# A change to a kernel

A Trainium2 kernel in Tile for eight cores. Each change is traced through the code before it is run; then its result is given, and at the end why.

## The inputs

From the reference program:

~~~python
kernel_name = 'mk_prb_d1_jaxref_r8_249ffe'
~~~

The reference program's inputs, by name, type and shape, before any split over the cores:

~~~text
L0_attn_u: bfloat16 [2, 2048, 128]
L0_attn_in_proj_w: bfloat16 [642, 128]
L0_attn_conv_w: bfloat16 [384, 1, 4]
L0_attn_conv_b: bfloat16 [384]
L0_attn_dt_bias: bfloat16 [2]
L0_attn_A_log: bfloat16 [2]
L0_attn_D_param: bfloat16 [2]
L0_attn_norm_w: bfloat16 [256]
L0_attn_out_proj_w: bfloat16 [128, 256]
L0_ffn_gate_w: bfloat16 [8, 128]
L0_ffn_w1: bfloat16 [8, 341, 128]
L0_ffn_w2: bfloat16 [8, 341, 128]
L0_ffn_w3: bfloat16 [8, 128, 341]
~~~

## The kernel

This version passes the check below.

~~~python
import contextlib
import numpy as np
import concourse.bass as bass
from concourse import mybir
BF = mybir.dt.bfloat16
F32 = mybir.dt.float32
ACT = mybir.ActivationFunctionType
ALU = mybir.AluOpType
ALL = ("core_a", "core_b", "hbm")
GROUPS = [list(range(8))]
M3 = (113, 113, 115)
BUFS = {"m": 2, "h1": 2, "h2": 2, "acc0": 1, "acc1": 1}
def input_shard_spec():
    return {
        "L0_ffn_w1": (ALL, None, None),
        "L0_ffn_w2": (ALL, None, None),
        "L0_ffn_w3": (ALL, None, None),
    }
def core_table():
    t = np.zeros((8, 128, 8), np.float32)
    for r in range(8):
        j = r % 4
        t[r, :, 0] = 1.0 if j > 0 else 0.0
        t[r, :, 1] = 1.0 if j > 0 else 0.0
        t[r, :, 2] = 1.0 if j > 1 else 0.0
        t[r, :, 3] = 1.0 if j > 2 else 0.0
        t[r, :, 4] = 1.0 - t[r, :, 2]
        t[r, :, 5] = 1.0 - t[r, :, 3]
    return t
def kernel(tc, ins, outs):
    nc = tc.nc
    pe, dve, act, pool, sp = nc.tensor, nc.vector, nc.scalar, nc.gpsimd, nc.sync
    u = ins["L0_attn_u"].rearrange("b l d -> (b l) d")
    ins = {k: (v[tuple(slice(None) for _ in v.shape)]) for k, v in ins.items()}
    win = ins["L0_attn_in_proj_w"]
    pid = nc.partition_id()
    table = nc.inline_tensor(core_table(), name="core_table")
    AP = bass.AP
    with (
        tc.sbuf_pool(name="sb", bufs=1) as sb,
        tc.sbuf_pool(name="rot", bufs=3) as rot,
        tc.psum_pool(name="ps", bufs=1) as ps,
        contextlib.ExitStack() as stack,
    ):
        walls = [sb.tile([128, 8, 2 * m + 128], BF, name=f"wall{j}") for j, m in enumerate(M3)]
        sall = sb.tile([128, 8, 130], BF, name="sall")
        bigs = [sb.tile([128, 8, 256], BF, name=f"big{h}") for h in range(2)]
        cc = stack.enter_context(tc.collective(replica_groups=GROUPS, shared_outs=[t[:] for t in (*walls, sall, *bigs)], sems=6))
        ET = mybir.EngineType
        stack.enter_context(tc.manual_schedule(engines={ET.Activation, ET.Pool, ET.PE, ET.DVE}))
        incs = []
        def send(k, dst, src):
            incs.append(cc.remote_dma_broadcast_einops(dst[:], src, remote_sem=cc.sems[k], repeat="R p f -> S p R f"))
        def arrived(k, dst):
            cc.wait_inc(cc.sems[k], incs[k], acquire=[dst[:]])
        def bank(name, tag="m"):
            return ps.tile([128, 512], F32, name=name, tag=tag, bufs=BUFS[tag])
        def bankb(name, tag="m"):
            return ps.tile([128, 1024], BF, name=name, tag=tag, bufs=BUFS[tag])
        def bcast_row(ap1d, n):
            return ap1d.unsqueeze(0).broadcast_to([128, n])
        alog = sb.tile([128, 2], BF, name="alog")
        act.dma_start(out=alog[:], in_=bcast_row(ins["L0_attn_A_log"], 2))
        wx = sb.tile([128, 3, 128], BF, name="wx")
        act.dma_start(out=wx[:], in_=win[256:640, :].rearrange("(p j) c -> p j c", j=3))
        cw = sb.tile([128, 3, 4], BF, name="cw")
        act.dma_start(out=cw[:], in_=ins["L0_attn_conv_w"].rearrange("(p j) o k -> p j (o k)", j=3))
        us = sb.tile([128, 5, 128], BF, name="us")
        pool.memset(us[:, 4, :], 0.0)
        onesb = sb.tile([128, 512], BF, name="onesb")
        dve.memset(onesb[:], 1.0)
        sp.dma_start(out=us[:, 0:4, :].rearrange("p (h j) c -> p h (j c)", h=2), in_=u[bass.ds(pid * 512, 512), :].rearrange("(h p j) c -> p h (j c)", h=2, j=2))
        sp.dma_start(out=us[0:3, 4, :], in_=u[bass.ds(((pid + 7) % 8) * 512 + 509, 3), :])
        tab = sb.tile([128, 8], F32, name="tab")
        sp.dma_start(out=tab[:], in_=table[bass.ds(pid, 1), :, :].rearrange("o p k -> p (o k)"))
        dg = sb.tile([10, 128], BF, name="dg")
        pool.dma_start(out=dg[0:2, :], in_=win[640:642, :])
        pool.dma_start(out=dg[2:10, :], in_=ins["L0_ffn_gate_w"][:, :])
        wz = sb.tile([128, 2, 128], BF, name="wz")
        sp.dma_start(out=wz[:], in_=win[0:256, :].rearrange("(p j) c -> p j c", j=2))
        w1n = sb.tile([115, 3, 128], BF, name="w1n")
        w2n = sb.tile([115, 3, 128], BF, name="w2n")
        w3n = sb.tile([128, 341], BF, name="w3n")
        for dst, src in ((w1n, ins["L0_ffn_w1"]), (w2n, ins["L0_ffn_w2"])):
            win3 = AP(tensor=src.tensor, offset=src.offset, ap=[[128, 115], [113 * 128, 3], [1, 128]])
            sp.dma_start(out=dst[:], in_=win3)
        sp.dma_start(out=w3n[:], in_=ins["L0_ffn_w3"][0, :, :])
        dtb = sb.tile([1, 2], BF, name="dtb")
        sp.dma_start(out=dtb[:], in_=ins["L0_attn_dt_bias"].unsqueeze(0))
        cbr = sb.tile([1, 384], BF, name="cbr")
        sp.dma_start(out=cbr[:], in_=ins["L0_attn_conv_b"].unsqueeze(0))
        dpar = sb.tile([128, 2], BF, name="dpar")
        sp.dma_start(out=dpar[:], in_=bcast_row(ins["L0_attn_D_param"], 2))
        cbc = sb.tile([128, 1], BF, name="cbc")
        for h in range(2):
            sp.dma_start(out=cbc[h * 64:(h + 1) * 64, :], in_=ins["L0_attn_conv_b"][320:384].unsqueeze(1))
        wo = sb.tile([128, 256], BF, name="wo")
        sp.dma_start(out=wo[:], in_=ins["L0_attn_out_proj_w"][:, :])
        nw = sb.tile([128, 2], BF, name="nw")
        sp.dma_start(out=nw[:], in_=ins["L0_attn_norm_w"].rearrange("(h p) -> p h", p=128))
        onesf = sb.tile([128, 128], F32, name="onesf")
        dve.memset(onesf[:], 1.0)
        epst = sb.tile([128, 1], F32, name="epst")
        dve.memset(epst[:], 1e-5)
        identb = sb.tile([128, 128], BF, name="identb")
        pool.affine_select(out=identb[:], in_=onesb[:, 0:128], pattern=[[1, 128]], compare_op=ALU.is_equal, fill=0.0, base=0, channel_multiplier=-1)
        wk = sb.tile([128, 3, 4, 128], BF, name="wk")
        def scale_taps(eng, j):
            eng.tensor_tensor(out=wk[:, j], in0=wx[:, j, :].unsqueeze(1).broadcast_to([128, 4, 128]), in1=cw[:, j, :].unsqueeze(2).broadcast_to([128, 4, 128]), op=ALU.mult)
        identf = sb.tile([128, 128], F32, name="identf")
        pool.affine_select(out=identf[:], in_=onesf[:], pattern=[[1, 128]], compare_op=ALU.is_equal, fill=0.0, base=0, channel_multiplier=-1)
        scale_taps(pool, 1)
        scale_taps(pool, 2)
        upf = sb.tile([128, 128], F32, name="upf")
        pool.affine_select(out=upf[:], in_=onesf[:], pattern=[[1, 128]], compare_op=ALU.is_ge, fill=0.0, base=0, channel_multiplier=-1)
        wss = [sb.tile([128, 2 * m + 128], BF, name=f"ws{j}") for j, m in enumerate(M3)]
        for j, m in enumerate(M3):
            pool.memset(wss[j][96:128, 2 * m:2 * m + 128], 0.0)
        warm = bank("warm")
        def warmup(n):
            for _ in range(n):
                pe.matmul(warm[:], lhsT=onesb[:, 0:128], rhs=onesb[:], start=True, stop=True)
        warmup(7)
        aneg = sb.tile([128, 2], F32, name="aneg")
        act.activation(out=aneg[:], in_=alog[:], func=ACT.Exp)
        st6 = sb.tile([128, 5, 6], F32, name="st6")
        mv = sb.tile([128, 5, 2], F32, name="mv")
        for i in range(5):
            dve.bn_stats(st6[:, i, :], us[:, i, :])
            dve.bn_aggr(mv[:, i, :], st6[:, i, :])
        rstd = sb.tile([128, 5], F32, name="rstd")
        act.activation(out=rstd[:], in_=mv[:, :, 1], func=ACT.Sqrt, bias=epst[:])
        dve.tensor_scalar(out=aneg[:], in0=aneg[:], scalar1=-1.0, scalar2=None, op0=ALU.mult)
        dve.reciprocal(out=rstd[:], in_=rstd[:])
        dve.tensor_tensor(out=rstd[:, 4:5], in0=rstd[:, 4:5], in1=tab[:, 0:1], op=ALU.mult)
        xn = sb.tile([128, 5, 128], BF, name="xn")
        for i in (4, 0, 1, 2, 3):
            dve.tensor_scalar(out=xn[:, i, :], in0=us[:, i, :], scalar1=mv[:, i, 0:1], scalar2=rstd[:, i:i + 1], op0=ALU.subtract, op1=ALU.mult)
        scale_taps(dve, 0)
        ptu = bankb("ptu")
        for i in range(4):
            pe.transpose(ptu[:, i * 128:(i + 1) * 128], us[:, i, :], identb[:])
        ptz = bankb("ptz", "acc0")
        wzT = sb.tile([128, 256], BF, name="wzT")
        dgT = sb.tile([128, 10], BF, name="dgT")
        for j in range(2):
            pe.transpose(ptz[:, j * 128:(j + 1) * 128], wz[:, j, :], identb[:])
        pe.transpose(ptz[:, 256:266], dg[:, :], identb[0:10, 0:10])
        act.copy(dgT[:], ptz[:, 256:266])
        uT = sb.tile([128, 512], BF, name="uT")
        act.copy(uT[:], ptu[:, 0:512])
        warmup(3)
        ptx = bankb("ptx", "h2")
        pe.transpose(ptx[:, 512:516], xn[0:4, 4, :], identb[0:4, 0:4])
        for i in range(4):
            pe.transpose(ptx[:, i * 128:(i + 1) * 128], xn[:, i, :], identb[:])
        xT = sb.tile([128, 516], BF, name="xT")
        def xpart(eng, h):
            o = xT[:, 4 + h * 256:260 + h * 256].rearrange("c (p j) -> c j p", j=2)
            i = ptx[:, h * 256:(h + 1) * 256].rearrange("c (j p) -> c j p", j=2)
            act.copy(o, i) if eng is act else eng.tensor_copy(o, i)
        dve.tensor_copy(xT[:, 1:4], ptx[:, 512:515])
        xpart(dve, 0)
        xpart(act, 1)
        wT = sb.tile([128, 4, 384], BF, name="wT")
        for hf in range(2):
            pt = bankb("ptw", "h1")
            for kk in range(2):
                for j in range(3):
                    o = kk * 384 + j * 128
                    pe.transpose(pt[:, o:o + 128], wk[:, j, hf * 2 + kk, :], identb[:])
            o = wT[:, hf * 2:hf * 2 + 2, :].rearrange("c k (p j) -> c k j p", j=3)
            i = pt[:, 0:768].rearrange("c (k j p) -> c k j p", k=2, j=3)
            if hf:
                act.copy(o, i)
            else:
                dve.tensor_copy(o, i)
        pdt = bank("pdt", "acc1")
        pdv = pdt[:, 0:8].rearrange("p (i h) -> p i h", h=2)
        pe.matmul(pdv, lhsT=onesb[0:1, 0:128], rhs=dtb[:].unsqueeze(1).broadcast_to([1, 4, 2]), start=True, stop=False, skip_group_check=True)
        for i in range(4):
            pe.matmul(pdv[:, i, :], lhsT=xT[:, 4 + i * 128:132 + i * 128], rhs=dgT[:, 0:2], start=False, stop=True, skip_group_check=True)
        dt = sb.tile([128, 2, 4], F32, name="dt")
        act.activation(out=dt[:], in_=pdv.rearrange("p i h -> p h i"), func=ACT.Softplus)
        dtA = sb.tile([128, 2, 4], F32, name="dtA")
        dve.tensor_tensor(out=dtA[:], in0=dt[:], in1=aneg[:].unsqueeze(2).broadcast_to([128, 2, 4]), op=ALU.mult)
        pxs = {}
        def conv_xb(i):
            px = pxs[i] = bank("px", "h1" if i < 2 else "h2")
            for k in range(4):
                pe.matmul(px[:, 0:320], lhsT=xT[:, i * 128 + k + 1:i * 128 + k + 129], rhs=wT[:, k, 0:320], start=(k == 0), stop=False)
            pe.matmul(px[:, 0:320], lhsT=onesb[0:1, 0:128], rhs=cbr[:, 0:320], start=False, stop=True)
        for j in range(3):
            m = M3[j]
            pt = ps.tile([128, 384], BF, name=f"ptf{j}", tag="m", bufs=2)
            pe.transpose(pt[:, 0:m], w1n[0:m, j, :], identb[0:m, 0:m])
            pe.transpose(pt[:, 128:128 + m], w2n[0:m, j, :], identb[0:m, 0:m])
            pe.transpose(pt[0:m, 256:384], w3n[:, j * 113:j * 113 + m], identb[:])
            if j == 0:
                conv_xb(0)
            src = pt[:, 0:256].rearrange("p (a b) -> p a b", a=2)[:, :, 0:m]
            dve.tensor_copy(wss[j][:, 0:2 * m].rearrange("p (a b) -> p a b", a=2), src)
            dve.tensor_copy(wss[j][0:m, 2 * m:2 * m + 128], pt[0:m, 256:384])
            send(j, walls[j], wss[j][:])
        pcum = bank("pcum", "acc1")
        pe.matmul(pcum[:, 0:8], lhsT=upf[:], rhs=dtA[:].rearrange("p h i -> p (h i)"), start=True, stop=True)
        cum = sb.tile([128, 2, 4], F32, name="cum")
        dve.tensor_copy(cum[:], pcum[:, 0:8].rearrange("p (h i) -> p h i", h=2))
        pg = bank("pg", "acc1")
        pgv = pg[:, 0:32].rearrange("p (i e) -> p i e", i=4)
        for i in range(4):
            pe.matmul(pgv[:, i, :], lhsT=uT[:, i * 128:(i + 1) * 128], rhs=dgT[:, 2:10], start=True, stop=True)
        pe.matmul(pg[:, 32:40], lhsT=onesb[:, 0:128], rhs=dgT[:, 2:10], start=True, stop=True)
        gs = sb.tile([128, 8], F32, name="gs")
        dve.tensor_copy(gs[:], pg[:, 32:40])
        lg = sb.tile([128, 4, 8], F32, name="lg")
        dve.tensor_tensor(out=lg[:], in0=gs[:].unsqueeze(1).broadcast_to([128, 4, 8]), in1=mv[:, 0:4, 0].unsqueeze(2).broadcast_to([128, 4, 8]), op=ALU.mult)
        dve.tensor_tensor(out=lg[:], in0=pgv, in1=lg[:], op=ALU.subtract)
        dve.tensor_tensor(out=lg[:], in0=lg[:], in1=rstd[:, 0:4].unsqueeze(2).broadcast_to([128, 4, 8]), op=ALU.mult)
        m8 = sb.tile([128, 4, 8], F32, name="m8")
        for i in range(4):
            dve.max(out=m8[:, i, :], in_=lg[:, i, :])
        ed = sb.tile([128, 4], F32, name="ed")
        dve.tensor_tensor(out=ed[:], in0=m8[:, :, 1], in1=m8[:, :, 0], op=ALU.subtract)
        act.activation(out=ed[:], in_=ed[:], func=ACT.Exp)
        L = sb.tile([128, 2, 4, 128], BF, name="L")
        Ld = sb.tile([128, 2, 4, 128], BF, name="Ld")
        Ec = sb.tile([128, 4, 128], F32, name="Ec")
        for h in range(2):
            pr = bank("pr")
            prv = pr[:].rearrange("p (i t) -> p i t", i=4)
            for i in range(4):
                pe.matmul(prv[:, i, :], lhsT=cum[:, h, i:i + 1].broadcast_to([128, 128]), rhs=identf[:], start=True, stop=True)
            ag = rot.tile([128, 4, 128], F32, name="ag", tag="ag", bufs=2)
            dve.tensor_tensor(out=ag[:], in0=prv, in1=cum[:, h, :].unsqueeze(2).broadcast_to([128, 4, 128]), op=ALU.subtract)
            act.activation(out=Ec[h * 64:(h + 1) * 64], in_=prv[h * 64:(h + 1) * 64], func=ACT.Exp)
            act.activation(out=L[:, h], in_=ag[:], func=ACT.Exp)
        iota = sb.tile([128, 8], F32, name="iota")
        pool.iota(iota[:], pattern=[[1, 8]], base=0, channel_multiplier=0, allow_small_or_imprecise_dtypes=True)
        c2w = sb.tile([128, 4, 2, 64], BF, name="c2w")
        for a in range(2):
            pool.tensor_copy(c2w[:, :, a, :], wT[:, :, 320:384])
        cbf = sb.tile([128, 1], F32, name="cbf")
        pool.tensor_copy(cbf[:], cbc[:])
        DI = sb.tile([128, 2, 128], BF, name="DI")
        for h in range(2):
            pool.tensor_tensor(out=DI[:, h, :], in0=identb[:], in1=dpar[:, h:h + 1].broadcast_to([128, 128]), op=ALU.mult)
        nw16 = sb.tile([128, 2], F32, name="nw16")
        pool.tensor_scalar(out=nw16[:], in0=nw[:], scalar1=16.0, scalar2=None, op0=ALU.mult)
        for h in range(2):
            pool.affine_select(out=L[:, h], in_=L[:, h], pattern=[[0, 4], [1, 128]], compare_op=ALU.is_ge, fill=0.0, base=0, channel_multiplier=-1)
            pool.tensor_tensor(out=Ld[:, h], in0=L[:, h], in1=dt[:, h, :].unsqueeze(2).broadcast_to([128, 4, 128]), op=ALU.mult)
        arrived(0, walls[0])
        ix = sb.tile([128, 4, 8], mybir.dt.uint32, name="ix")
        for i in range(4):
            dve.max_index(out=ix[:, i, :], in_max=m8[:, i, :], in_values=lg[:, i, :])
        ixf = sb.tile([128, 4, 2], F32, name="ixf")
        dve.tensor_copy(ixf[:], ix[:, :, 0:2])
        oh = sb.tile([128, 2, 4, 8], F32, name="oh")
        for k in range(2):
            dve.tensor_tensor(out=oh[:, k], in0=iota[:].unsqueeze(1).broadcast_to([128, 4, 8]), in1=ixf[:, :, k].unsqueeze(2).broadcast_to([128, 4, 8]), op=ALU.is_equal)
        tw = sb.tile([128, 2, 4], F32, name="tw")
        dve.tensor_scalar(out=tw[:, 1], in0=ed[:], scalar1=1.0, scalar2=None, op0=ALU.add)
        dve.reciprocal(out=tw[:, 0], in_=tw[:, 1])
        dve.tensor_tensor(out=tw[:, 1], in0=ed[:], in1=tw[:, 0], op=ALU.mult)
        for k in range(2):
            dve.tensor_tensor(out=oh[:, k], in0=oh[:, k], in1=tw[:, k].unsqueeze(2).broadcast_to([128, 4, 8]), op=ALU.mult)
        route = sb.tile([128, 4, 8], BF, name="route")
        dve.tensor_tensor(out=route[:], in0=oh[:, 0], in1=oh[:, 1], op=ALU.add)
        conv_xb(1)
        ptr = bankb("ptr")
        for i in range(4):
            pe.transpose(ptr[0:8, i * 128:(i + 1) * 128], route[:, i, :], identb[:])
        rT = sb.tile([8, 512], BF, name="rT")
        for h in range(2):
            dve.tensor_copy(rT[:, h * 256:(h + 1) * 256].rearrange("c (p j) -> c j p", j=2), ptr[0:8, h * 256:(h + 1) * 256].rearrange("c (j p) -> c j p", j=2))
        Rb = sb.tile([128, 8, 512], BF, name="Rb")
        for e in range(8):
            sp.dma_start(out=Rb[:, e, :], in_=rT[e:e + 1, :].unsqueeze(1).broadcast_to([1, 128, 512]))
        conv_xb(2)
        conv_xb(3)
        pc = bank("pc", "acc1")
        for k in range(4):
            pe.matmul(pc[:], lhsT=c2w[:, k].rearrange("p a b -> p (a b)"), rhs=xT[:, k + 1:k + 513], start=(k == 0), stop=(k == 3))
        act.copy(wzT[:].rearrange("c (p j) -> c j p", j=2), ptz[:, 0:256].rearrange("c (j p) -> c j p", j=2))
        xB = sb.tile([128, 4, 320], BF, name="xB")
        for i in range(4):
            act.activation(out=xB[:, i, :], in_=pxs[i][:, 0:320], func=ACT.Silu)
        C2 = sb.tile([128, 512], BF, name="C2")
        act.activation(out=C2[:], in_=pc[:], func=ACT.Silu, bias=cbf[:])
        sz = sb.tile([128, 2, 512], BF, name="sz")
        def gate_z(h):
            pz = bank("pz")
            pe.matmul(pz[:], lhsT=wzT[:, h * 128:(h + 1) * 128], rhs=xT[:, 4:516], start=True, stop=True)
            act.activation(out=sz[:, h, :], in_=pz[:], func=ACT.Silu)
        xrT = sb.tile([128, 8, 512], BF, name="xrT")
        units = [(hf, j, q) for hf in range(2) for j in range(3) for q in range(4)]
        accs = [None, None]
        live = {}
        def first(n):
            hf, j, q = units[n]
            m, wv = M3[j], walls[j]
            p1 = bank("p1", "h1")
            for e2 in range(2):
                pe.matmul(p1[0:m, e2 * 256:(e2 + 1) * 256], lhsT=wv[:, 2 * q + e2, 0:m], rhs=xT[:, 4 + hf * 256:260 + hf * 256], start=True, stop=True)
            s1 = rot.tile([128, 512], BF, name="s1", tag="s1", bufs=6)
            act.activation(out=s1[0:m, :], in_=p1[0:m, :], func=ACT.Silu)
            live[n] = s1
        def second(n):
            hf, j, q = units[n]
            m, wv = M3[j], walls[j]
            p2 = bank("p2", "h2")
            for e2 in range(2):
                pe.matmul(p2[0:m, e2 * 256:(e2 + 1) * 256], lhsT=wv[:, 2 * q + e2, m:2 * m], rhs=xrT[:, 2 * q + e2, hf * 256:(hf + 1) * 256], start=True, stop=True)
            a = rot.tile([128, 512], BF, name="a", tag="a", bufs=4)
            dve.tensor_tensor(out=a[0:m, :], in0=live[n][0:m, :], in1=p2[0:m, :], op=ALU.mult)
            live[n] = a
        def third(n):
            hf, j, q = units[n]
            m, wv = M3[j], walls[j]
            if accs[hf] is None:
                accs[hf] = ps.tile([128, 2, 128], F32, name="acc", tag=f"acc{hf}", bufs=1)
            av = live.pop(n)[:].rearrange("p (e t j) -> p e j t", e=2, j=2)
            for e2 in range(2):
                for jj in range(2):
                    pe.matmul(accs[hf][:, jj, :], lhsT=av[0:m, e2, jj, :], rhs=wv[0:m, 2 * q + e2, 2 * m:2 * m + 128],
                              start=(j == 0 and q == 0 and e2 == 0 and jj == 0), stop=(j == 2 and q == 3 and e2 == 1), skip_group_check=True)
        o = outs[0].rearrange("b l d -> (b l) d").rearrange("(r h p j) c -> h p r (j c)", r=8, h=2, j=2)
        def finish_half(hf):
            res = sb.tile([128, 2, 128], BF, name=f"res{hf}")
            dve.tensor_tensor(out=res[:], in0=t1[:, 2 * hf:2 * hf + 2], in1=accs[hf][:], op=ALU.add)
            send(4 + hf, bigs[hf], res[:].rearrange("p j c -> p (j c)"))
        def store_half(hf):
            arrived(4 + hf, bigs[hf])
            for q in range(2):
                sp.dma_start(out=o[hf][:, 4 * q:4 * q + 4, :], in_=bigs[hf][:, 4 * q:4 * q + 4, :])
        BT = sb.tile([64, 512], BF, name="BT")
        Bw = sb.tile([128, 4, 2, 64], BF, name="Bw")
        Mt = sb.tile([128, 2, 4, 128], BF, name="Mt")
        R = sb.tile([128, 3, 128], F32, name="R")
        pay = sb.tile([128, 130], BF, name="pay")
        pp = sb.tile([128, 3], F32, name="pp")
        CE = sb.tile([128, 512], BF, name="CE")
        sel = sb.tile([128, 3, 130], BF, name="sel")
        cf = sb.tile([128, 4], F32, name="cf")
        sin = sb.tile([128, 128], F32, name="sin")
        stot = sb.tile([128, 4, 128], BF, name="stot")
        yg = sb.tile([128, 2, 512], BF, name="yg")
        sq = sb.tile([128, 2, 512], BF, name="sq")
        woT = sb.tile([128, 2, 128], BF, name="woT")
        rr = sb.tile([128, 4], F32, name="rr")
        rsx = sb.tile([128, 4], F32, name="rsx")
        rsg = sb.tile([128, 4], mybir.dt.int32, name="rsg")
        rst = sb.tile([128, 4], F32, name="rst")
        t1 = sb.tile([128, 4, 128], F32, name="t1")
        held = {}
        def bt():
            ptb = bankb("ptb")
            for i in range(4):
                pe.transpose(ptb[0:64, i * 128:(i + 1) * 128], xB[:, i, 256:320], identb[:])
            dve.tensor_copy(BT[:], ptb[0:64, 0:512])
        def weighted_b():
            for h in range(2):
                pool.tensor_tensor(out=Bw[:, :, h, :], in0=xB[:, :, 256:320], in1=Ld[:, h, :, 127].unsqueeze(2).broadcast_to([128, 4, 64]), op=ALU.mult)
        def decays():
            dve.tensor_copy(pp[:, 0:1], Ec[:, 0, 127:128])
            for i in range(1, 3):
                dve.tensor_tensor(out=pp[:, i:i + 1], in0=pp[:, i - 1:i], in1=Ec[:, i, 127:128], op=ALU.mult)
            dve.tensor_tensor(out=pay[:, 128:130].bitcast(F32), in0=pp[:, 2:3], in1=Ec[:, 3, 127:128], op=ALU.mult)
        def states():
            psS = bank("psS")
            for i in range(4):
                for h in range(2):
                    pe.matmul(psS[h * 64:(h + 1) * 64, i * 128:(i + 1) * 128], lhsT=Bw[:, i, h, :], rhs=xB[:, i, h * 128:(h + 1) * 128], start=True, stop=True)
            dve.tensor_copy(R[:, 0, :], psS[:, 0:128])
            for i in range(1, 4):
                dst = R[:, i, :] if i < 3 else pay[:, 0:128]
                dve.scalar_tensor_tensor(out=dst, in0=R[:, i - 1, :], scalar=Ec[:, i, 127:128], in1=psS[:, i * 128:(i + 1) * 128], op0=ALU.mult, op1=ALU.add)
            send(3, sall, pay[:])
        def gram():
            pgm = held["pgm"] = bank("pgm")
            for i in range(4):
                pe.matmul(pgm[:, i * 128:(i + 1) * 128], lhsT=BT[:, i * 128:(i + 1) * 128], rhs=C2[0:64, i * 128:(i + 1) * 128], start=True, stop=True)
        def mix(h):
            dve.tensor_tensor(out=Mt[:, h], in0=Ld[:, h], in1=held["pgm"][:].rearrange("p (i t) -> p i t", i=4), op=ALU.mult)
            pool.tensor_tensor(out=Mt[:, h], in0=Mt[:, h], in1=DI[:, h, :].unsqueeze(1).broadcast_to([128, 4, 128]), op=ALU.add)
        def carry_in():
            arrived(3, sall)
            dve.tensor_copy(sel[:], sall[:, bass.ds((pid // 4) * 4, 3), :])
            selD = sel[:, :, 128:130].bitcast(F32)
            dve.tensor_scalar(out=cf[:, 3:4], in0=selD[:, 1, :], scalar1=tab[:, 2:3], scalar2=tab[:, 4:5], op0=ALU.mult, op1=ALU.add)
            dve.tensor_scalar(out=cf[:, 2:3], in0=selD[:, 2, :], scalar1=tab[:, 3:4], scalar2=tab[:, 5:6], op0=ALU.mult, op1=ALU.add)
            dve.tensor_scalar(out=cf[:, 1:2], in0=cf[:, 2:3], scalar1=tab[:, 2:3], scalar2=None, op0=ALU.mult)
            dve.tensor_scalar(out=cf[:, 0:1], in0=cf[:, 2:3], scalar1=cf[:, 3:4], scalar2=tab[:, 1:2], op0=ALU.mult, op1=ALU.mult)
        def carry_mix():
            dve.tensor_scalar(out=sin[:], in0=sel[:, 0, 0:128], scalar1=cf[:, 0:1], scalar2=None, op0=ALU.mult)
            dve.scalar_tensor_tensor(out=sin[:], in0=sel[:, 1, 0:128], scalar=cf[:, 1:2], in1=sin[:], op0=ALU.mult, op1=ALU.add)
            dve.scalar_tensor_tensor(out=sin[:], in0=sel[:, 2, 0:128], scalar=tab[:, 3:4], in1=sin[:], op0=ALU.mult, op1=ALU.add)
        def chunk_states():
            dve.tensor_copy(stot[:, 0, :], sin[:])
            for i in range(1, 4):
                dve.scalar_tensor_tensor(out=stot[:, i, :], in0=sin[:], scalar=pp[:, i - 1:i], in1=R[:, i - 1, :], op0=ALU.mult, op1=ALU.add)
        def outputs(h):
            py = bank("py")
            hs = slice(h * 64, (h + 1) * 64)
            for i in range(4):
                d = py[:, i * 128:(i + 1) * 128]
                pe.matmul(d, lhsT=xB[:, i, h * 128:(h + 1) * 128], rhs=Mt[:, h, i, :], start=True, stop=False)
                pe.matmul(d, lhsT=stot[hs, i, :], rhs=CE[hs, i * 128:(i + 1) * 128], start=False, stop=True)
            dve.tensor_tensor(out=yg[:, h, :], in0=py[:], in1=sz[:, h, :], op=ALU.mult)
            pool.tensor_tensor(out=sq[:, h, :], in0=yg[:, h, :], in1=yg[:, h, :], op=ALU.mult)
        def out_weights():
            pto = bankb("pto")
            for h in range(2):
                pe.transpose(pto[:, h * 128:(h + 1) * 128], wo[:, h * 128:(h + 1) * 128], identb[:])
            for h in range(2):
                dve.tensor_scalar(out=woT[:, h, :], in0=pto[:, h * 128:(h + 1) * 128], scalar1=nw16[:, h:h + 1], scalar2=None, op0=ALU.mult)
        def square_sums():
            pss = held["pss"] = bank("pss")
            sqv = sq[:].rearrange("p h (q t j) -> p h q j t", q=2, j=2)
            for i in range(4):
                for h in range(2):
                    pe.matmul(pss[:, i:i + 1], lhsT=sqv[:, h, i // 2, i % 2, :], rhs=onesb[:, 0:1], start=(h == 0), stop=(h == 1))
            dve.tensor_scalar(out=rsx[:], in0=pss[:, 0:4], scalar1=256e-5, scalar2=None, op0=ALU.add)
            dve.tensor_scalar(out=rsg[:], in0=rsx[:].bitcast(mybir.dt.int32), scalar1=1, scalar2=None, op0=ALU.logical_shift_right)
            dve.tensor_scalar(out=rr[:].bitcast(mybir.dt.int32), in0=rsg[:], scalar1=-1.0, scalar2=float(0x5F3759DF), op0=ALU.mult, op1=ALU.add)
        def newton(k):
            if k == 0:
                dve.tensor_tensor(out=rst[:], in0=rr[:], in1=rr[:], op=ALU.mult)
            elif k == 1:
                dve.scalar_tensor_tensor(out=rst[:], in0=rst[:], scalar=-0.5, in1=rsx[:], op0=ALU.mult, op1=ALU.mult)
            else:
                dve.scalar_tensor_tensor(out=rr[:], in0=rst[:], scalar=1.5, in1=rr[:], op0=ALU.add, op1=ALU.mult)
        def project():
            pm = held["pm"] = bank("pm")
            ygv = yg[:].rearrange("p h (q t j) -> p h q j t", q=2, j=2)
            for i in range(4):
                for h in range(2):
                    pe.matmul(pm[:, i * 128:(i + 1) * 128], lhsT=ygv[:, h, i // 2, i % 2, :], rhs=woT[:, h, :], start=(h == 0), stop=(h == 1))
        def residual(hf):
            for i in range(2 * hf, 2 * hf + 2):
                dve.scalar_tensor_tensor(out=t1[:, i, :], in0=held["pm"][:, i * 128:(i + 1) * 128], scalar=rr[:, i:i + 1], in1=us[:, i, :], op0=ALU.mult, op1=ALU.add)
        def scaled(*es):
            for e in es:
                dve.tensor_tensor(out=xrT[:, e, :], in0=xT[:, 4:516], in1=Rb[:, e, :], op=ALU.mult)
        weighted_b()
        gate_z(0)
        bt()
        gate_z(1)
        decays()
        states()
        gram()
        mix(0)
        first(0)
        scaled(0, 1)
        first(1)
        mix(1)
        pool.tensor_tensor(out=CE[:], in0=C2[:], in1=Ec[:].rearrange("p i t -> p (i t)"), op=ALU.mult)
        first(2)
        scaled(2, 3)
        second(0)
        first(3)
        scaled(4, 5)
        second(1)
        scaled(6, 7)
        arrived(1, walls[1])
        arrived(2, walls[2])
        plan = {
            2: [out_weights],
            3: [carry_in],
            4: [carry_mix],
            5: [chunk_states],
            6: [lambda: outputs(0)],
            7: [lambda: outputs(1)],
            9: [square_sums, project],
            15: [lambda: residual(0), lambda: finish_half(0)],
            16: [lambda: residual(1)],
            19: [lambda: store_half(0)],
        }
        for i in range(9):
            plan.setdefault(10 + i // 2, []).append(lambda i=i: newton(i % 3))
        AHEAD = 4
        for n in range(24):
            if n + AHEAD < 24:
                first(n + AHEAD)
            third(n)
            for f in plan.get(n, ()):
                f()
            if n + 2 < 24:
                second(n + 2)
        finish_half(1)
        store_half(1)
~~~

## The check

Each version is built for the chip and then run in the instruction-level simulator with its race detector on. The run must end, and the outputs must be finite and agree with the reference within bounds. A version can fail by a data race, a semaphore race, a deadlock, NaN or inf, wrong values, a read of memory that it has not written, or a refusal by the build. The simulator fills memory that was never written with NaN and refuses most reads of bytes that still belong to an earlier tile. Tile gives a tile its slot at its first write; tiles of one tag take their slots in the order in which the code first writes them, while other ready work may be reordered; a deadlock over slots is found when the kernel is built.

## Change 1, to the kernel above

~~~diff
--- before.py
+++ after.py
@@ -77,7 +77,6 @@
         pool.dma_start(out=dg[0:2, :], in_=win[640:642, :])
         pool.dma_start(out=dg[2:10, :], in_=ins["L0_ffn_gate_w"][:, :])
         wz = sb.tile([128, 2, 128], BF, name="wz")
-        sp.dma_start(out=wz[:], in_=win[0:256, :].rearrange("(p j) c -> p j c", j=2))
         w1n = sb.tile([115, 3, 128], BF, name="w1n")
         w2n = sb.tile([115, 3, 128], BF, name="w2n")
         w3n = sb.tile([128, 341], BF, name="w3n")
@@ -89,6 +88,7 @@
         sp.dma_start(out=dtb[:], in_=ins["L0_attn_dt_bias"].unsqueeze(0))
         cbr = sb.tile([1, 384], BF, name="cbr")
         sp.dma_start(out=cbr[:], in_=ins["L0_attn_conv_b"].unsqueeze(0))
+        sp.dma_start(out=wz[:], in_=win[0:256, :].rearrange("(p j) c -> p j c", j=2))
         dpar = sb.tile([128, 2], BF, name="dpar")
         sp.dma_start(out=dpar[:], in_=bcast_row(ins["L0_attn_D_param"], 2))
         cbc = sb.tile([128, 1], BF, name="cbc")
@@ -107,17 +107,17 @@
         wk = sb.tile([128, 3, 4, 128], BF, name="wk")
         def scale_taps(eng, j):
             eng.tensor_tensor(out=wk[:, j], in0=wx[:, j, :].unsqueeze(1).broadcast_to([128, 4, 128]), in1=cw[:, j, :].unsqueeze(2).broadcast_to([128, 4, 128]), op=ALU.mult)
+        for j in range(3):
+            scale_taps(pool, j)
         identf = sb.tile([128, 128], F32, name="identf")
         pool.affine_select(out=identf[:], in_=onesf[:], pattern=[[1, 128]], compare_op=ALU.is_equal, fill=0.0, base=0, channel_multiplier=-1)
-        scale_taps(pool, 1)
-        scale_taps(pool, 2)
         upf = sb.tile([128, 128], F32, name="upf")
         pool.affine_select(out=upf[:], in_=onesf[:], pattern=[[1, 128]], compare_op=ALU.is_ge, fill=0.0, base=0, channel_multiplier=-1)
         wss = [sb.tile([128, 2 * m + 128], BF, name=f"ws{j}") for j, m in enumerate(M3)]
         for j, m in enumerate(M3):
             pool.memset(wss[j][96:128, 2 * m:2 * m + 128], 0.0)
-        warm = bank("warm")
         def warmup(n):
+            warm = bank("warm", "acc0")
             for _ in range(n):
                 pe.matmul(warm[:], lhsT=onesb[:, 0:128], rhs=onesb[:], start=True, stop=True)
         warmup(7)
@@ -127,41 +127,41 @@
         mv = sb.tile([128, 5, 2], F32, name="mv")
         for i in range(5):
             dve.bn_stats(st6[:, i, :], us[:, i, :])
+        for i in range(5):
             dve.bn_aggr(mv[:, i, :], st6[:, i, :])
         rstd = sb.tile([128, 5], F32, name="rstd")
         act.activation(out=rstd[:], in_=mv[:, :, 1], func=ACT.Sqrt, bias=epst[:])
         dve.tensor_scalar(out=aneg[:], in0=aneg[:], scalar1=-1.0, scalar2=None, op0=ALU.mult)
+        unused = sb.tile([128, 1], F32, name="unused")
+        act.activation(out=unused[:], in_=epst[:], func=ACT.Softplus)
         dve.reciprocal(out=rstd[:], in_=rstd[:])
         dve.tensor_tensor(out=rstd[:, 4:5], in0=rstd[:, 4:5], in1=tab[:, 0:1], op=ALU.mult)
         xn = sb.tile([128, 5, 128], BF, name="xn")
         for i in (4, 0, 1, 2, 3):
             dve.tensor_scalar(out=xn[:, i, :], in0=us[:, i, :], scalar1=mv[:, i, 0:1], scalar2=rstd[:, i:i + 1], op0=ALU.subtract, op1=ALU.mult)
-        scale_taps(dve, 0)
         ptu = bankb("ptu")
         for i in range(4):
             pe.transpose(ptu[:, i * 128:(i + 1) * 128], us[:, i, :], identb[:])
-        ptz = bankb("ptz", "acc0")
-        wzT = sb.tile([128, 256], BF, name="wzT")
+        ptd = bankb("ptd", "acc1")
+        pe.transpose(ptd[:, 0:10], dg[:, :], identb[0:10, 0:10])
         dgT = sb.tile([128, 10], BF, name="dgT")
-        for j in range(2):
-            pe.transpose(ptz[:, j * 128:(j + 1) * 128], wz[:, j, :], identb[:])
-        pe.transpose(ptz[:, 256:266], dg[:, :], identb[0:10, 0:10])
-        act.copy(dgT[:], ptz[:, 256:266])
-        uT = sb.tile([128, 512], BF, name="uT")
-        act.copy(uT[:], ptu[:, 0:512])
+        act.copy(dgT[:], ptd[:, 0:10])
         warmup(3)
-        ptx = bankb("ptx", "h2")
-        pe.transpose(ptx[:, 512:516], xn[0:4, 4, :], identb[0:4, 0:4])
-        for i in range(4):
-            pe.transpose(ptx[:, i * 128:(i + 1) * 128], xn[:, i, :], identb[:])
-        xT = sb.tile([128, 516], BF, name="xT")
-        def xpart(eng, h):
-            o = xT[:, 4 + h * 256:260 + h * 256].rearrange("c (p j) -> c j p", j=2)
-            i = ptx[:, h * 256:(h + 1) * 256].rearrange("c (j p) -> c j p", j=2)
-            act.copy(o, i) if eng is act else eng.tensor_copy(o, i)
-        dve.tensor_copy(xT[:, 1:4], ptx[:, 512:515])
-        xpart(dve, 0)
-        xpart(act, 1)
+        ptfs = []
+        def expert_T(j):
+            m = M3[j]
+            pt = ps.tile([128, 384], BF, name=f"ptf{j}", tag="h2" if j else "m", bufs=2)
+            pe.transpose(pt[:, 0:m], w1n[0:m, j, :], identb[0:m, 0:m])
+            pe.transpose(pt[:, 128:128 + m], w2n[0:m, j, :], identb[0:m, 0:m])
+            pe.transpose(pt[0:m, 256:384], w3n[:, j * 113:j * 113 + m], identb[:])
+            src = pt[:, 0:256].rearrange("p (a b) -> p a b", a=2)[:, :, 0:m]
+            act.copy(wss[j][:, 0:2 * m].rearrange("p (a b) -> p a b", a=2), src)
+            act.copy(wss[j][0:m, 2 * m:2 * m + 128], pt[0:m, 256:384])
+            send(j, walls[j], wss[j][:])
+        expert_T(0)
+        warmup(1)
+        expert_T(1)
+        warmup(1)
         wT = sb.tile([128, 4, 384], BF, name="wT")
         for hf in range(2):
             pt = bankb("ptw", "h1")
@@ -171,10 +171,15 @@
                     pe.transpose(pt[:, o:o + 128], wk[:, j, hf * 2 + kk, :], identb[:])
             o = wT[:, hf * 2:hf * 2 + 2, :].rearrange("c k (p j) -> c k j p", j=3)
             i = pt[:, 0:768].rearrange("c (k j p) -> c k j p", k=2, j=3)
-            if hf:
-                act.copy(o, i)
-            else:
-                dve.tensor_copy(o, i)
+            dve.tensor_copy(o, i)
+        ptx = bankb("ptx", "acc0")
+        pe.transpose(ptx[:, 512:516], xn[0:4, 4, :], identb[0:4, 0:4])
+        for i in range(4):
+            pe.transpose(ptx[:, i * 128:(i + 1) * 128], xn[:, i, :], identb[:])
+        xT = sb.tile([128, 516], BF, name="xT")
+        act.copy(xT[:, 1:4], ptx[:, 512:515])
+        for h in range(2):
+            act.copy(xT[:, 4 + h * 256:260 + h * 256].rearrange("c (p j) -> c j p", j=2), ptx[:, h * 256:(h + 1) * 256].rearrange("c (j p) -> c j p", j=2))
         pdt = bank("pdt", "acc1")
         pdv = pdt[:, 0:8].rearrange("p (i h) -> p i h", h=2)
         pe.matmul(pdv, lhsT=onesb[0:1, 0:128], rhs=dtb[:].unsqueeze(1).broadcast_to([1, 4, 2]), start=True, stop=False, skip_group_check=True)
@@ -190,18 +195,10 @@
             for k in range(4):
                 pe.matmul(px[:, 0:320], lhsT=xT[:, i * 128 + k + 1:i * 128 + k + 129], rhs=wT[:, k, 0:320], start=(k == 0), stop=False)
             pe.matmul(px[:, 0:320], lhsT=onesb[0:1, 0:128], rhs=cbr[:, 0:320], start=False, stop=True)
-        for j in range(3):
-            m = M3[j]
-            pt = ps.tile([128, 384], BF, name=f"ptf{j}", tag="m", bufs=2)
-            pe.transpose(pt[:, 0:m], w1n[0:m, j, :], identb[0:m, 0:m])
-            pe.transpose(pt[:, 128:128 + m], w2n[0:m, j, :], identb[0:m, 0:m])
-            pe.transpose(pt[0:m, 256:384], w3n[:, j * 113:j * 113 + m], identb[:])
-            if j == 0:
-                conv_xb(0)
-            src = pt[:, 0:256].rearrange("p (a b) -> p a b", a=2)[:, :, 0:m]
-            dve.tensor_copy(wss[j][:, 0:2 * m].rearrange("p (a b) -> p a b", a=2), src)
-            dve.tensor_copy(wss[j][0:m, 2 * m:2 * m + 128], pt[0:m, 256:384])
-            send(j, walls[j], wss[j][:])
+        expert_T(2)
+        uT = sb.tile([128, 512], BF, name="uT")
+        act.copy(uT[:], ptu[:, 0:512])
+        conv_xb(0)
         pcum = bank("pcum", "acc1")
         pe.matmul(pcum[:, 0:8], lhsT=upf[:], rhs=dtA[:].rearrange("p h i -> p (h i)"), start=True, stop=True)
         cum = sb.tile([128, 2, 4], F32, name="cum")
@@ -235,6 +232,9 @@
             dve.tensor_tensor(out=ag[:], in0=prv, in1=cum[:, h, :].unsqueeze(2).broadcast_to([128, 4, 128]), op=ALU.subtract)
             act.activation(out=Ec[h * 64:(h + 1) * 64], in_=prv[h * 64:(h + 1) * 64], func=ACT.Exp)
             act.activation(out=L[:, h], in_=ag[:], func=ACT.Exp)
+        conv_xb(1)
+        conv_xb(2)
+        conv_xb(3)
         iota = sb.tile([128, 8], F32, name="iota")
         pool.iota(iota[:], pattern=[[1, 8]], base=0, channel_multiplier=0, allow_small_or_imprecise_dtypes=True)
         c2w = sb.tile([128, 4, 2, 64], BF, name="c2w")
@@ -267,7 +267,6 @@
             dve.tensor_tensor(out=oh[:, k], in0=oh[:, k], in1=tw[:, k].unsqueeze(2).broadcast_to([128, 4, 8]), op=ALU.mult)
         route = sb.tile([128, 4, 8], BF, name="route")
         dve.tensor_tensor(out=route[:], in0=oh[:, 0], in1=oh[:, 1], op=ALU.add)
-        conv_xb(1)
         ptr = bankb("ptr")
         for i in range(4):
             pe.transpose(ptr[0:8, i * 128:(i + 1) * 128], route[:, i, :], identb[:])
@@ -277,8 +276,10 @@
         Rb = sb.tile([128, 8, 512], BF, name="Rb")
         for e in range(8):
             sp.dma_start(out=Rb[:, e, :], in_=rT[e:e + 1, :].unsqueeze(1).broadcast_to([1, 128, 512]))
-        conv_xb(2)
-        conv_xb(3)
+        ptz = bankb("ptz", "acc0")
+        for j in range(2):
+            pe.transpose(ptz[:, j * 128:(j + 1) * 128], wz[:, j, :], identb[:])
+        wzT = sb.tile([128, 256], BF, name="wzT")
         pc = bank("pc", "acc1")
         for k in range(4):
             pe.matmul(pc[:], lhsT=c2w[:, k].rearrange("p a b -> p (a b)"), rhs=xT[:, k + 1:k + 513], start=(k == 0), stop=(k == 3))
@@ -404,9 +405,9 @@
             py = bank("py")
             hs = slice(h * 64, (h + 1) * 64)
             for i in range(4):
-                d = py[:, i * 128:(i + 1) * 128]
-                pe.matmul(d, lhsT=xB[:, i, h * 128:(h + 1) * 128], rhs=Mt[:, h, i, :], start=True, stop=False)
-                pe.matmul(d, lhsT=stot[hs, i, :], rhs=CE[hs, i * 128:(i + 1) * 128], start=False, stop=True)
+                pe.matmul(py[:, i * 128:(i + 1) * 128], lhsT=xB[:, i, h * 128:(h + 1) * 128], rhs=Mt[:, h, i, :], start=(i == 0), stop=False, skip_group_check=True)
+            for i in range(4):
+                pe.matmul(py[:, i * 128:(i + 1) * 128], lhsT=stot[hs, i, :], rhs=CE[hs, i * 128:(i + 1) * 128], start=False, stop=True, skip_group_check=True)
             dve.tensor_tensor(out=yg[:, h, :], in0=py[:], in1=sz[:, h, :], op=ALU.mult)
             pool.tensor_tensor(out=sq[:, h, :], in0=yg[:, h, :], in1=yg[:, h, :], op=ALU.mult)
         def out_weights():
~~~

### Trace

1. Hunks in the diff's order.
 - The `wz` load moves behind the `cbr` load on `sp`.
 - `scale_taps` for j=0,1,2 all go to `pool`, ahead of `identf`; the `dve` call goes away.
 - `warm` becomes one tile per `warmup` call, under tag "acc0".
 - `bn_stats` and `bn_aggr` become two loops; a scratch `unused` [128,1] takes a Softplus of `epst`.
 - `dg` is transposed into `ptd` (acc1).
 - `ptx` moves from h2 to acc0, and `xT` is written wholly by `act`.
 - `expert_T` replaces the later loop; ptf0 uses tag m, ptf1 and ptf2 use h2; copies move to `act`.
 - Both `wT` halves are copied by `dve`.
 - The `uT` copy moves behind `expert_T(2)`.
 - `conv_xb(0..3)` move earlier; `ptz` moves behind the `Rb` loads.
 - `outputs` runs two loops with `start=(i == 0)`.

2. Slots of "acc0" (one bank). First writes in code order: warm(7), warm(3), warm(1), warm(1), `ptx`, `ptz`, then `acc` in `third(0)`. The warm tiles are touched by PE alone, so each is done before PE reaches the next. `ptx` is read by three `act.copy` calls into `xT`. Could `ptz` wait for something behind it? Those copies stand on `act` before the dt Softplus, and PE itself needs `xT` at `pdv` and `conv_xb`, so they precede. `ptz` is read by `act.copy(wzT[:]...)`, which follows only pending exps on `act`. `third(0)` comes after `gate_z`, which needs `wzT`. No cycle in acc0.

3. Slots of "acc1": `ptd`, `pdt`, `pcum`, `pg`, `pc`, `acc`. `ptd` is freed by `act.copy(dgT[:], ptd[:, 0:10])`, whose predecessors on `act` are Exp, Sqrt and Softplus, fed by DMAs and `dve`. `pdt` is freed by the dt Softplus. `pcum` needs that dt through `dtA` anyway. `pg` is read by `dve` into `gs` and `lg`, and `pc` by Silu into `C2`, long before `third(12)`. The order closes.

4. Slots of "m" (two), up to `ptr`: `ptu`, `ptf0`, `pr` h=0, `pr` h=1, `ptr`. `ptu` is now held until the late `act.copy(uT[:], ptu[:, 0:512])`. Does a third m tile get written before that copy can run? Between them stand only `ptf0` and tiles of other tags, so both slots suffice. When `pr` comes, `ptf0` has been read by two `act` copies, and `pg` before it already needed `uT`. `ptr` waits on the `ag`/`Ec` reads of `pr`, none of which needs later PE work.

5. Slots of "h2" (two): ptf1, ptf2, px2, px3, then the `p2` tiles. px2 waits for the `act` copies of ptf1, px3 for those of ptf2; both are earlier on `act` than `uT`, and `pg` on PE depends on `uT`. Slots of "h1": ptw0, ptw1, px0, px1, `p1`. `dve.tensor_copy(o, i)` frees each ptw, and px0 reads `wT` anyway. px0 to px3 stay live until the `xB` Silu calls. Could anything needed before those calls want h1 or h2? The `pr`, `ptr`, `ptz`, `pc` tiles use m, acc0, acc1, so no; `first(0)` comes after `xB`.

6. Banks: 2+2+2+1+1 = 8. `bankb` is 1024 bf16 = 2 KiB, and [128,384] bf16 is 768 bytes; each fits a bank. The only SBUF growth is `unused`.

7. Engine cycles before the exchange. On `act`: `dgT`, ptf0 copies, ptf1 copies, `xT`, dt, ptf2 copies, `uT`. On PE: `ptu`, `ptd`, expert 0, expert 1, ptw, `ptx`, `pdv`, expert 2, conv 0. Each `act` entry needs only PE work listed before it, and PE needs `wk`, `xn`, `identb` from `pool` and `dve`. On `dve` the ptw copies follow `xn`; no `dve` entry before them needs `act` beyond Sqrt and Exp. `dve` depends on `pool` only for `us` memset data. `send` calls still run 0, 1, 2, so `incs[k]` keeps its index, and all three precede `arrived(0, ...)`; which queue a send occupies is not printed. Even on `pool`, everything ahead of it (`wk`, `identf`, `upf` and the memsets among it) is free of it.

8. Is every byte written before its reader? `wss[j]` gets zeros in rows 96..127 from `pool`, then `act` writes rows 0..m-1 of those columns; the overlap in rows 96..m-1 is a write-after-write that Tile tracks. For m=113 rows 113..127 keep zeros; columns 0..225 are filled over all 128 partitions. The source view selects columns 0..m-1 and 128..127+m, both transposed. The odd count of 113 zeroes half-word 113, as the Trainium skill's PSUM page says for 2-byte transposes; column 113 is not read, and 128 is an aligned start. The w3 slice ends at 226+115 = 341, the width of `w3n`.

9. `xT`: columns 1..3 from `ptx` 512..514, 4..515 in two halves. Lowest read is i=0,k=0: column 1; the highest is i=3,k=3: 388..515. The reads by `pdv` and `conv_xb` come after the writes. The permutation `"c (j p) -> c j p"` is the same as in the removed `xpart`. `wzT` is now allocated before its copy, `wz` is loaded far earlier, and `dgT` is written before `pdv`. `xpart` has no remaining caller.

10. Operands. `pool` multiplies SBUF `wx` by `cw` into SBUF, so no PSUM reaches GpSimd. `act` reads bf16 PSUM and writes SBUF, which the PSUM page permits. `epst` is set by `dve.memset` before the extra Softplus; nothing reads `unused`. Splitting the statistics loops leaves `bn_aggr` i behind `bn_stats` i on the same engine, with Tile's dependency.

11. `outputs(h)`. Do columns 128..511 lose a stale-free start? At i=0, `start=True` writes columns 0..127 over 128 partitions; per the PSUM page that clears the bits of the whole 2 KiB bank on all four quadrants. i=1,2,3 then find clear bits and overwrite, setting their own columns. The second loop finds all set and adds `stot`/`CE` once per block. No later start intervenes, so no partial sum is dropped; PE completes matmuls in order. The second loop for h=1 uses K rows 64..127 against K=128 in the first; the old body issued that same pair of tile shapes into the bank, alternating. Does this now overlap illegally? The full-height tile uses those very rows, so the two are not disjoint row tiles; and the four half-height ones share one row group. `dve` reads `py` after all eight.

12. Weighing: slot orders close for all five tags, exchange indices are unchanged, and values are algebraically the same. The riskiest new access is the start-less write of blocks 1..3 in `py`, closed by `start=(i == 0)` clearing the bank. The next is `ptu` held late, closed by two m slots. Forecast: the version should pass; the residual doubt lies in the unprinted send queue.

Verdict before the run: it passes the check (chance of passing: 90 in 100).

### Result

The version passed the check.

## Why change 1 passed

A near version deadlocked:

~~~text
concourse.bass_interp.DeadlockException: Deadlock detected!
Tile ptf0_226 (needed by I-227, InstMatmult from kernel.py::154) is waiting for a slot of tag 'm' of pool 'ps' (bufs=2); all of that tag's slots are held by ptu_214, warm_179.
If the tiles on a line above must be live at the same time, raise bufs= for their tag or give some of them another tag.
Core 0, ins I-228, InstMatmult from kernel.py::155 deadlocked waiting for instruction I-227, InstMatmult from kernel.py::154 to start in instruction I-228
Core 0, ins I-229, InstMatmult from kernel.py::156 deadlocked waiting for instruction I-227, InstMatmult from kernel.py::154 to start in instruction I-229
[cut]
~~~

From that version to this one:

~~~diff
--- before.py
+++ after.py
@@ -117,6 +117,6 @@
         for j, m in enumerate(M3):
             pool.memset(wss[j][96:128, 2 * m:2 * m + 128], 0.0)
-        warm = bank("warm")
         def warmup(n):
+            warm = bank("warm", "acc0")
             for _ in range(n):
                 pe.matmul(warm[:], lhsT=onesb[:, 0:128], rhs=onesb[:], start=True, stop=True)
~~~

Tag "m" has two slots, and that is where this change could most easily have broken. `ptu` now keeps its slot until `act.copy(uT[:], ptu[:, 0:512])`, which the change puts after `expert_T(2)`. `ptf0`, also tag "m", is written in `expert_T(0)` before that copy. So the one remaining slot must be free by then.

The line that frees it is `warm = bank("warm", "acc0")` inside `warmup`. In the near version the single tile `warm = bank("warm")` served every call, among them the `warmup(1)` that stands after `expert_T(0)`. Its slot could not be released before that later use. The message says just this: `ptf0_226` waits for tag 'm', held by `ptu_214` and `warm_179`. PE could not reach the later warm-up past `ptf0`, and `ptu` waited for an `act` copy behind the copies of `ptf0`.

In this version each call has its own tile in "acc0", touched by PE alone and finished before the next call. The rule, two slots for tag "m" and a release only after the last use, comes from `BUFS`, from the code's order and from the message. In the kernel before the change a shared `warm` was harmless: its last call, `warmup(3)`, came before the next "m" tile, `ptf0`, and the `uT` copy preceded that call.

The trace in hindsight. The forecast was right. Steps 2 and 4 decided it: step 2 gives each warm-up its own "acc0" tile, and step 4 counts only `ptu` and `ptf0` live in "m".

Step 1 is false in "`conv_xb(0..3)` move earlier" as to `conv_xb(0)`: it stood between the transposes of `ptf0` and those of `ptf1`, and it now stands after `expert_T(2)`. Only `conv_xb(1)` to `conv_xb(3)` move earlier. The forecast does not rest on this, since steps 5 and 7 use the new order.

Step 7 holds in "Each `act` entry needs only PE work listed before it": the `xT` copies need the `ptx` transposes, its PE list puts `ptx` after expert 1 with ptw between, and its `act` list puts ptf0, ptf1, then `xT`, dt, ptf2, `uT`. The two orders agree. 

Step 7 left the queue a send occupies open, as unprinted; the pass shows no deadlock there in the simulator. Step 11's accumulation rests on the Trainium skill's PSUM page; the chip was not run.

To carry over. When a change makes a PSUM tile's last read later or interleaves reuse of a scratch tile with new tiles, count for each tag which tiles are still unreleased at the first write of the next one, including a tile whose only remaining use is a later scratch write.
